# A change to a kernel

A Trainium2 kernel in raw Bass. Each change is traced through the code before it is run; then its result is given, and at the end why.

## The inputs

The reference program's inputs, by name, type and shape:

~~~text
x: float32 [4, 256, 256]
ctx_2048: float32 [4, 256, 256]
itok_BxS_13_99985: int32 [4, 256]
L0_attn_Wq: float32 [256, 256]
L0_attn_Wk: float32 [256, 256]
L0_attn_Wv: float32 [256, 256]
L0_attn_Wo: float32 [256, 256]
L0_xattn_gamma: float32 []
L0_ffn_w_up: float32 [512, 256]
L0_ffn_w_down: float32 [256, 512]
L1_attn_Wq: float32 [256, 32, 64]
L1_attn_bq: float32 [32, 64]
L1_attn_Wk: float32 [256, 8, 64]
L1_attn_bk: float32 [8, 64]
L1_attn_Wv: float32 [256, 8, 64]
L1_attn_bv: float32 [8, 64]
L1_attn_Wo: float32 [32, 64, 256]
L1_attn_bo: float32 [256]
L1_attn_sinks: float32 [32]
L1_ffn_gate_w: float32 [32, 256]
L1_ffn_Wg: float32 [32, 256, 96]
L1_ffn_Wu: float32 [32, 256, 96]
L1_ffn_Wd: float32 [32, 96, 256]
L1_ffn_cWg: float32 [16, 256, 128]
L1_ffn_cWu: float32 [16, 256, 128]
L1_ffn_cWd: float32 [16, 128, 256]
~~~

## The kernel

This version passes the check below. Parts that the changes do not touch are left out, as marked.

~~~python
import numpy as np
import concourse.bass as bass
from concourse import mybir
from contextlib import ExitStack
F32 = mybir.dt.float32
F32R = mybir.dt.float32r
BF16 = mybir.dt.bfloat16
U32 = mybir.dt.uint32
ALU = mybir.AluOpType
ACT = mybir.ActivationFunctionType
AX = mybir.AxisListType
B, S, D = 4, 256, 256
P = 128
NT = B * S // P
KD = D // P
H0, DK0 = 16, 16
HX, DX = 8, 32
I0 = 512
H1, HKV, D1 = 32, 8, 64
NQ1, NKV1 = H1 * D1, HKV * D1
NE, INTER = 32, 96
NC, CINTER = 16, 128
TOPK = 4
# ... lines 24 to 26 left out
NSORT = (NT * P + B * (P - 1)) // P
# ... lines 28 to 32 left out
MAGIC = 12582912.0
# ... lines 34 to 38 left out
class Chain:
    def __init__(self, eng, sem):
        self.eng, self.sem, self.n = eng, sem, 0
    def link(self, ins):
        self.n += 1
        ins.then_inc(self.sem, 1)
        self.eng.wait_ge(self.sem, self.n)
class Store:
    def __init__(self, nc, stack, passing=True):
        self.nc, self.stack, self.passing = nc, stack, passing
    def sb(self, name, shape, dt=F32):
        return self.stack.enter_context(self.nc.sbuf_tensor(name, shape, dt))
    def ps(self, name, shape, dt=F32):
        return self.stack.enter_context(self.nc.psum_tensor(name, shape, dt))
    spent = []
    def sem(self, name):
        sem = self.nc.alloc_semaphore(name)
        if self.passing:
            Store.spent.append(sem)
        return sem
# ... lines 59 to 64 left out
        self.groups, self.rows, self.q, self.k, self.v, self.out, self.merged = groups, rows, q, k, v, out, merged
def head_attention(nc, c, name, heads, *, mask=None, scale=1.0, sinks=None, new_sinks=()):
    slots = 2 * heads.groups
    R = heads.rows
    LT = 2
    with ExitStack() as stack:
        st = Store(nc, stack)
# ... lines 72 to 84 left out
        shifted = st.sem(name + "_shifted")
# ... lines 86 to 88 left out
        normed = st.sem(name + "_normed")
# ... lines 90 to 92 left out
        mixed = st.sem(name + "_mixed")
        stored = st.sem(name + "_stored")
# ... lines 95 to 151 left out
        def _(dve):
            def peak(t):
                dve.wait_ge(scored, t + 1)
                if mask is not None:
                    need(dve, expd, 4 * (t - 1))
                    for n in range(4):
                        first = sinks(t // 2, 2 * (t % 2) + n // 2, 1) if sinks is not None else 3.0e38
# ... lines 159 to 192 left out
        def _(act):
            def exps(t):
# ... lines 195 to 198 left out
                for n in range(4):
                    act.wait_ge(maxed, 4 * t + n + 1)
                    src = Sm[:, t % 2, n, 0:width] if mask is not None else psS[:, 2 * (t % 2) + n // 2, n % 2, :]
                    nc.scalar.activation(Pr[:, t % 4, n, :], src, ACT.Exp, bias=nm[:, t % 2, n:n + 1],
                                         scale=scale if mask is None else -1.0,
# ... lines 204 to 215 left out
        def _(pool):
            def sink(t):
                need(pool, expd, 4 * (t - 1))
                first = sinks(t // 2, 2 * (t % 2), 2)
                pool.tensor_copy(Sm[:, t % 2, :, S].rearrange("p (u t) -> p u t", u=2),
                                 first.unsqueeze(2).to_broadcast([P, 2, 2])).then_inc(sunk, 1)
            def norm(t):
                pool.wait_ge(recip, t + 1)
                p = Pr[:, t % 4, :, 0:S]
                pool.tensor_tensor(p, p, rd[:, t % 2, :].unsqueeze(2).to_broadcast([P, 4, S]),
                                   ALU.mult).then_inc(normed, 1)
# ... lines 227 to 233 left out
class Norm:
    def __init__(self, nc, consts, st, name, R=None):
        self.nc = nc
        self.R = st.sb(name + "_R", [P, NT, D]) if R is None else R
        self.stats = st.sb(name + "_stats", [P, NT, 6])
        self.mv = st.sb(name + "_mv", [P, NT, 2])
        self.std = st.sb(name + "_std", [P, NT])
        self.rstd = st.sb(name + "_rstd", [P, NT])
# ... lines 242 to 245 left out
        self.normed = st.sem(name + "_normed")
    def begin(self, dve):
        self.chain = Chain(dve, self.chain_sem)
    def stat(self, t, last=None):
        self.chain.link(self.nc.vector.bn_stats(self.stats[:, t, :], self.R[:, t, :]))
        done = self.nc.vector.bn_aggr(self.mv[:, t, :], self.stats[:, t, :])
        if t == NT - 1 if last is None else last:
            done.then_inc(self.has_var, 1)
# ... lines 254 to 260 left out
    def root(self, act):
        act.wait_ge(self.has_var, 1)
        self.nc.scalar.activation(self.std[:, :], self.mv[:, :, 1], ACT.Sqrt,
                                  bias=self.eps[:, 0:1]).then_inc(self.has_std, 1)
    def apply(self, dve, out):
        dve.wait_ge(self.has_std, 1)
        self.chain.link(self.nc.vector.reciprocal(self.rstd[:, :], self.std[:, :]))
        for t in range(NT):
            self.nc.vector.tensor_scalar(out[:, t, :], self.R[:, t, :], self.mv[:, t, 0:1],
                                         self.rstd[:, t:t + 1], ALU.subtract,
                                         ALU.mult).then_inc(self.normed, 1)
def staggered(stages, count=NT):
    for time in range(count + len(stages) - 1):
        for s in reversed(range(len(stages))):
            if 0 <= time - s < count and stages[s] is not None:
                stages[s](time - s)
class Ternary:
    def __init__(self, st):
        self.TU = st.sb("TU", [P, KD, I0], BF16)
        self.TD = st.sb("TD", [P, I0 // P, D], BF16)
        self.scale = st.sb("w_scale", [P, 2])
def project_0(nc, c, XT, W0, QT, KT, V, WU, WD, identb, ternary, loads, load_w0, load_rest):
    QK = 4 * P
    with ExitStack() as stack:
        st = Store(nc, stack)
        ps = st.ps("p0_ps", [P, 2, 512])
        psV = st.ps("p0_psV", [P, 2, 512])
# ... lines 288 to 291 left out
        wtmp = st.sb("p0_wtmp", [P, 2, 1024])
        wabs = st.sb("p0_wabs", [P, 2])
        winv = st.sb("p0_winv", [P, 2])
# ... lines 295 to 300 left out
        v_made = st.sem("p0_v_made")
        v_kept = st.sem("p0_v_kept")
        w_abs = st.sem("p0_w_abs")
        w_mean = st.sem("p0_w_mean")
        order = st.sem("p0_dve")
# ... lines 306 to 310 left out
        def _(pe):
            def turn(t):
                pe.wait_ge(roped, 2 * t + 2)
                need(pe, kept, t - 1)
                for a in range(2):
                    rows = padded[:, t % 2, a].rearrange("p h d -> p (h d)")
                    for g in range(4):
                        last = nc.tensor.transpose(psT[:, t % 2, a, g * P:(g + 1) * P],
                                                   rows[:, g * P:(g + 1) * P], c["ident"])
                last.then_inc(turned, 1)
            pe.wait_ge(loads["w0"], 16)
            for t in range(NT):
                pe.wait_ge(loads["xT%d" % (t // 4)], 16)
                need(pe, rot, 3 * (t - 1))
                for k in range(KD):
                    last = nc.tensor.matmul(ps[:, t % 2, :], XT[:, k, t * P:(t + 1) * P], W0[:, k, 0:QK],
# ... lines 327 to 332 stand in the diff
                last.then_inc(v_made, 1)
# ... lines 334 to 345 stand in the diff
                dve.wait_ge(made, t + 1)
                need(dve, roped, 2 * (t - 1))
                nc.vector.tensor_tensor(T1[:, t % 2, :].rearrange("p (r j) -> p r j", j=8),
                                        ps[:, t % 2, :].rearrange("p (r j) -> p r j", j=8),
                                        c["cos0"][:, t % 2, :].unsqueeze(1).to_broadcast([P, 64, 8]),
                                        ALU.mult).then_inc(rot, 1)
                out = T2[:, t % 2, :].rearrange("p (a e h j) -> p e a h j", a=2, e=2, h=H0)
                src = ps[:, t % 2, :].rearrange("p (a e h j) -> p e a h j", a=2, e=2, h=H0)
                for e in range(2):
                    nc.vector.tensor_tensor(
                        out[:, e], src[:, 1 - e],
                        c["sin0"][:, t % 2, e, :].unsqueeze(1).unsqueeze(1).to_broadcast([P, 2, H0, 8]),
                        ALU.mult).then_inc(rot, 1)
                if t == 3:
                    dve.wait_ge(loads["wff"], 32)
# ... lines 361 to 380 stand in the diff
            pool.memset(V[:], 0.0).then_inc(cleared, 1)
            pool.wait_ge(cleared, 1)
# ... lines 383 to 393 left out
        def _(act):
# ... lines 395 to 403 left out
            for t in range(NT):
                act.wait_ge(v_made, t + 1)
                out = V.rearrange("p (b g) k (h d) -> p b g k h d", g=4, h=4)[:, t // 2, :, t % 2, :, 0:DK0]
                nc.scalar.activation(out, psV[:, t % 2, 0:D].rearrange("p (g h d) -> p g h d", g=4, h=4),
                                     ACT.Copy).then_inc(v_kept, 1)
# ... lines 409 to 411 left out
class Layer0Plan:
    LAG = 2
    def __init__(self):
        order = (("self", 0), ("self", 1), ("self", 2), ("self", 3), ("cross", 0), ("cross", 1), ("cross", 2),
# ... lines 416 to 434 left out
def layer_0(nc, c, X, QT, KT, V, AT, WO0, CTX, CT, GM, loads):
# ... lines 436 to 438 left out
    with ExitStack() as stack:
        st = Store(nc, stack)
        R = st.sb("l0_R", [P, NT, D])
# ... lines 442 to 449 left out
        mv = st.sb("l0_mv", [P, 2, NT, 2])
        var = st.sb("l0_var", [P, 2, NT])
        rstd = st.sb("l0_rstd", [P, 2, NT])
# ... lines 453 to 462 left out
        def _(pe):
            def score(t):
# ... lines 465 to 470 left out
                for qt in range(2):
                    for u in range(2):
                        n = 2 * (t % 2) + u
                        rows = slice(n * 32, (n + 1) * 32)
# ... lines 475 to 482 left out
            def turn(t):
                pe.wait_ge(s["normed"], t + 1)
# ... lines 485 to 491 left out
                            last = nc.tensor.transpose(psT[:, u, at:at + P], p, c["ident"])
                        else:
                            last = nc.tensor.matmul(psT[:, u, at:at + P], p, c["ident"], start=True, stop=True)
                    last.then_inc(s["turned"], 1)
            def mix(t):
# ... lines 497 to 504 left out
                for n in range(4):
                    rows = slice(n * 32, (n + 1) * 32)
# ... lines 507 to 541 left out
        def _(dve):
# ... lines 543 to 575 left out
                    nc.vector.tensor_copy(AT[:, 4 * b + g, :], psO[:, unit % 2, 0:S]).then_inc(s["stored"], 1)
# ... lines 577 to 586 left out
            def take(i):
# ... lines 588 to 591 left out
                nc.vector.tensor_tensor(R[:, 2 * b:2 * b + 2, :], psO[:, unit % 2, :].rearrange("p (t d) -> p t d", t=2),
                                        X[:, 2 * b:2 * b + 2, :], ALU.add).then_inc(s["stored"], 1)
                dve.wait_ge(s["stored"], unit + 1)
# ... lines 595 to 603 left out
            def apply(which, b):
                dve.wait_ge(s["has_rstd"], roots.index((which, b)) + 1)
                for t in (2 * b, 2 * b + 1):
                    nc.vector.tensor_scalar(X[:, t, :], R[:, t, :], mv[:, which, t, 0:1], rstd[:, which, t:t + 1],
                                            ALU.subtract, ALU.mult).then_inc(s["cross_x" if which else "self_x"], 1)
# ... lines 609 to 631 left out
        def _(act):
            def exps(t):
                need(act, s["turned"], 2 * (t - 3))
                need(act, s["recip"], t - 1)
                for n in range(4):
                    act.wait_ge(s["maxed"], 4 * t + n + 1)
                    n_keys = plan.keys(t, n % 2)
                    nc.scalar.activation(Pr[:, t % 4, n, 0:n_keys], Sm[:, t % 2, n, 0:n_keys], ACT.Exp,
                                         bias=nm[:, t % 2, n:n + 1], scale=-1.0, accum_out=den[:, t % 2, n:n + 1]).then_inc(s["expd"], 1)
            def keep(t):
                act.wait_ge(s["turned"], 2 * t + 1)
                i = t // 2
                if i >= 2:
                    act.wait_ge(s["mixed"], plan.unit[i - 2] + 1)
# ... lines 646 to 653 left out
        def _(pool):
            link = Chain(pool, s["rooted"]).link
            def norm(t):
# ... lines 657 to 664 left out
                last.then_inc(s["normed"], 1)
            def root(n):
                which, b = roots[n]
                pool.wait_ge(s["has_var"], n + 1)
                tiles = slice(2 * b, 2 * b + 2)
# ... lines 670 to 685 left out
        self.index = st.sb("or_index", [P, NSORT, 2], U32)
        self.owner = st.sb("or_owner", [1, NOWN], mybir.dt.int32)
def output_1(nc, c, X, QT, WO1, BO1, TOK, order, unsorted, stored, W_in, w_in, loads):
    with ExitStack() as stack:
        st = Store(nc, stack)
        E = B
# ... lines 692 to 695 left out
        ln = Norm(nc, c, st, "o1")
# ... lines 697 to 702 left out
        first = st.sb("or_first", [P, E])
# ... lines 704 to 710 left out
        in_place = st.sb("or_in_place", [P, NT, P], F32R)
        number = st.sb("or_number", [P, NSORT])
        empty = st.sb("or_empty", [P, NSORT])
# ... lines 714 to 726 stand in the diff
                pe.wait_ge(s["own"], 1)
                mine = own.rearrange("p t e -> p (t e)")
                nc.tensor.matmul(psR[:, 0:NT * E], c["before"], mine, start=True, stop=True)
                nc.tensor.matmul(psR[:, NT * E:2 * NT * E], c["ones"], mine, start=True,
                                 stop=True).then_inc(s["ranked"], 1)
            def invert():
                pe.wait_ge(s["owned"], 1)
                nc.tensor.matmul(psN[0:1, 0:NOWN], owner[:, 0:1], c["ident"][0:NOWN, 0:NOWN],
# ... lines 735 to 754 left out
        def _(pool):
            pool.wait_ge(s["located"], 1)
            pool.tensor_tensor(in_tile[:, :, :], in_tile[:, :, :].bitcast(F32),
                               c["pairs"][:, 0:NT].unsqueeze(2).to_broadcast([P, NT, NSORT + 1]),
                               ALU.mult).then_inc(s["numbered"], 1)
        @block.vector
        def _(dve):
# ... lines 762 to 766 left out
            def own_experts():
# ... lines 768 to 775 left out
                nc.vector.tensor_tensor(own[:, :, :], ge[:, :, 0:E], ge[:, :, 1:E + 1],
                                        ALU.subtract).then_inc(s["own"], 1)
# ... lines 778 to 807 left out
                link(nc.vector.tensor_scalar(over[:, :], end[0:NOWN, :], c["pairs"][0:NOWN, 0:1], None, ALU.is_lt))
# ... lines 809 to 831 left out
            for t in range(NT):
                dve.wait_ge(s["made"], t + 1)
                nc.vector.tensor_tensor(ln.R[:, t, :], ps[:, t % 4, 0:D], X[:, t, :],
                                        ALU.add).then_inc(s["taken"], 1)
                dve.wait_ge(s["taken"], t + 1)
                ln.stat(t)
# ... lines 838 to 840 left out
                    indices()
            ln.apply(dve, X)
# ... lines 843 to 848 stand in the diff
        TU, TD, wsc = ternary.TU, ternary.TD, ternary.scale
        xt = st.sb("ff_xt", [P, KD, P])
# ... lines 851 to 853 left out
        hr = st.sb("ff_hr", [P, I0])
        h = st.sb("ff_h", [P, I0])
# ... lines 856 to 875 left out
        ln = Norm(nc, c, st, "ff")
# ... lines 877 to 879 left out
        ident, identb = c["ident"], c["identb"]
# ... lines 881 to 948 left out
        def _(act):
# ... lines 950 to 954 left out
            def round1(t):
                act.wait_ge(s["q1"], t + 1)
                need(act, s["q1T"], t)
                nc.scalar.activation(q1b[:, :], q1[:, :], ACT.Copy, bias=-MAGIC).then_inc(s["q1b"], 1)
# ... lines 959 to 963 left out
            def relu(t):
                act.wait_ge(s["up"], t + 1)
                nc.scalar.activation(hr[:, :], psU[:, :], ACT.Relu,
                                     scale=dq[:, 0, t:t + 1]).then_inc(s["hr"], 1)
# ... lines 968 to 1053 left out
def project_1(nc, c, X, W1, BQK, BV, QT, KT, V, loads):
    PAIRS1 = HKV // 4 + HKV
    with ExitStack() as stack:
        st = Store(nc, stack)
        XT = st.sb("p1_XT", [P, KD, NT * P])
        T = st.sb("p1_T", [P, 2, 4, 512])
        E = st.sb("p1_E", [P, 3, 2, 512])
        ps = st.ps("p1_ps", [P, 3, 2, 512])
        psX = st.ps("p1_psX", [P, KD, 2 * P])
        psV = st.ps("p1_psV", [P, 512])
# ... lines 1064 to 1071 left out
        v_kept = st.sem("p1_v_kept")
# ... lines 1073 to 1088 left out
        def move(queue, e, moved):
            for i, (n, g) in enumerate(jobs):
                queue.wait_ge(roped, 2 * i + 1 + e)
# ... lines 1092 to 1142 left out
        def _(dve):
            def value(t):
                dve.wait_ge(v_made, t + 1)
                out = V.rearrange("p (v b) k d -> p v b k d", b=B)[:, :, t // 2, t % 2, :]
                nc.vector.tensor_tensor(out, psV.rearrange("p (v d) -> p v d", v=HKV),
                                        BV.rearrange("p (v d) -> p v d", v=HKV), ALU.add).then_inc(v_kept, 1)
# ... lines 1149 to 1165 left out
        def _(pool):
            for i in range(len(jobs)):
                pool.wait_ge(turned, i + 1)
                need(pool, moved_e[i % 3], landed(i - 3))
                pool.tensor_tensor(E[:, i % 3, 0, :], T[:, i % 2, 0, :], T[:, i % 2, 2, :],
                                   ALU.subtract).then_inc(roped, 1)
# ... lines 1172 to 1178 stand in the diff
        xg = st.sb("te_xg", [P, NSORT, D])
        xt = st.sb("te_xt", [P, 2, KD, P])
        sg = st.sb("te_sg", [P, 2, D])
# ... lines 1182 to 1185 left out
        R = st.sb("te_R", [P, NT, D + 2])
        std = st.sb("te_std", [P, NT])
        rstd = st.sb("te_rstd", [P, NT])
# ... lines 1189 to 1194 left out
        psL = st.ps("te_psL", [P, 512])
        gathered = [st.sem("te_gathered%d" % k) for k in range(NSORT)]
        back = [st.sem("te_back%d" % g) for g in range(G)]
# ... lines 1198 to 1214 stand in the diff
                    in_offset=bass.IndirectOffsetOnAxis(ap=order.index[:, k, 0:1], axis=0),
                    bounds_check=NT * P - 1, oob_is_err=True).then_inc(gathered[k], 16)
            for k in range(NSORT):
                pool.wait_ge(s["mixed"], k + 1)
                pool.indirect_dma_start(
                    out=mixed, out_offset=bass.IndirectOffsetOnAxis(ap=order.index[:, k, 1:2], axis=0),
# ... lines 1221 to 1223 left out
        def _(pe):
# ... lines 1225 to 1236 left out
            def x_turn(k):
                pe.wait_ge(gathered[k], 16)
# ... lines 1239 to 1259 left out
            def z_turn(g):
                pe.wait_ge(s["normed"], 2 * g + 2)
                need(pe, s["zt"], g - 1)
                for t in range(2):
                    for kk in range(KD):
                        last = nc.tensor.transpose(psX[:, g % 2, (2 * t + kk) * P:(2 * t + kk + 1) * P],
                                                   X[:, 2 * g + t, kk * P:(kk + 1) * P], c["ident"][:, :])
                last.then_inc(s["zT"], 1)
            def logit(g):
                pe.wait_ge(s["zt"], g + 1)
                if g == 0:
                    pe.wait_ge(loads["gate"], 16)
                for t in range(2):
                    for kk in range(KD):
# ... lines 1274 to 1280 stand in the diff
                act.wait_ge(s["xT"], k + 1)
                need(act, s["h"], k - 1)
                nc.scalar.activation(xt[:, k % 2], psX[:, k % 2, 0:D].rearrange("p (k t) -> p k t", k=KD),
# ... lines 1284 to 1294 left out
            def root(g):
                act.wait_ge(back[g], 16)
                nc.scalar.activation(std[:, 2 * g:2 * g + 2], R[:, 2 * g:2 * g + 2, D + 1], ACT.Sqrt,
                                     bias=c["eps"][:, 0:1]).then_inc(s["std"], 1)
# ... lines 1299 to 1305 left out
            for g in range(G):
                act.dma_start(R[:, 2 * g:2 * g + 2, :],
                              mixed[g * 2 * P:(g + 1) * 2 * P].rearrange("(t p) d -> p t d", p=P)
                              ).then_inc(back[g], 16)
# ... lines 1310 to 1318 left out
            act.wait_ge(s["logits"], G)
# ... lines 1320 to 1324 left out
        def _(dve):
            def gated(k):
                dve.wait_ge(s["sg"], k + 1)
                need(dve, s["aT"], k - 1)
                nc.vector.tensor_tensor(a[:, k % 2, :], psH[:, k % 2, 0:D], sg[:, k % 2, :],
                                        ALU.mult).then_inc(s["a"], 1)
            def take(k):
# ... lines 1332 to 1335 left out
                nc.vector.bn_stats(stats[:, k, :], y[:, k, 0:D]).then_inc(s["stat"], 1)
                dve.wait_ge(s["stat"], k + 1)
                nc.vector.bn_aggr(y[:, k, D:D + 2], stats[:, k, :]).then_inc(s["mixed"], 1)
            staggered([None, gated, None, take], NSORT)
            for g in range(G):
                pair = slice(2 * g, 2 * g + 2)
                dve.wait_ge(back[g], 16)
                dve.wait_ge(s["std"], g + 1)
                nc.vector.reciprocal(rstd[:, pair], std[:, pair]).then_inc(s["rstd"], 1)
                dve.wait_ge(s["rstd"], g + 1)
                for t in range(2 * g, 2 * g + 2):
                    nc.vector.tensor_scalar(X[:, t, :], R[:, t, 0:D], R[:, t, D:D + 1], rstd[:, t:t + 1],
                                            ALU.subtract, ALU.mult).then_inc(s["normed"], 1)
def route(nc, c, tiles):
    with ExitStack() as stack:
        st = Store(nc, stack)
# ... lines 1352 to 1354 left out
        top = st.sb("ro_top", [P, NT, 8])
# ... lines 1356 to 1360 left out
        before = st.sb("ro_before", [P, P], BF16)
        ones = st.sb("ro_ones", [P, P], BF16)
        full = st.sb("ro_full", [P, NE])
        ends = st.sb("ro_ends", [P, 2, NE + NE // 2])
        first = st.sb("ro_first", [P, NE])
# ... lines 1366 to 1409 left out
        def _(act):
            nc.scalar.activation(before[:, :], c["before"], ACT.Copy)
            nc.scalar.activation(ones[:, :], c["ones"], ACT.Copy).then_inc(s["bf16"], 1)
            act.wait_ge(s["shift"], 1)
# ... lines 1414 to 1416 left out
        def _(pool):
            for k in range(TOPK):
                which = slice(k * NT, (k + 1) * NT)
                pool.wait_ge(s["located"], k + 1)
                pool.tensor_tensor(in_tile[:, which, :], in_tile[:, which, :].bitcast(F32),
                                   c["pairs"][:, which].unsqueeze(2).to_broadcast([P, NT, NTILE]),
                                   ALU.mult).then_inc(s["numbered"], 1)
        @block.vector
        def _(dve):
# ... lines 1426 to 1442 left out
            nc.vector.tensor_reduce(nmx[:, :], lg[:, :, :], AX.X, ALU.max, negate=True).then_inc(s["shift"], 1)
# ... lines 1444 to 1462 left out
            link(nc.vector.tensor_scalar(over[:, :], end[0:NHALF, :], c["pairs"][0:NHALF, 0:1], None, ALU.is_lt))
# ... lines 1464 to 1488 left out
QSIZE, KSIZE, VSIZE = HKV * 2 * B * S, HKV * B * S, 32 * 2 * D1
class Weights:
    def __init__(self, room, spare):
        c_size = NC * KD * 2 * CINTER
        assert c_size + NE * D == QSIZE and NE * KD * 2 * INTER == KSIZE + VSIZE
        self.c_in = room[:, 0:c_size].rearrange("p (a n) -> p a n", n=2 * CINTER)
        self.w_out = room[:, c_size:QSIZE].rearrange("p (a n) -> p a n", n=D)
        self.w_in = room[:, QSIZE:].rearrange("p (a n) -> p a n", n=2 * INTER)
        self.c_out = spare.rearrange("p (a n) -> p a n", n=D)
        self.room = room
    def sums(self):
# ... lines 1500 to 1510 stand in the diff
        self.chunk = st.sb("ti_chunk", [1, NHALF], mybir.dt.int32)
        self.index = st.sb("ti_index", [P, NTILE, 2], U32)
        self.weight = st.sb("ti_weight", [P, TOPK, NT])
        self.total = st.sb("ti_total", [P, NT])
    def take(self, spare):
# ... lines 1516 to 1522 stand in the diff
        xt = st.sb("ex_xt", [P, 2, KD, P])
        sg = st.sb("ex_sg", [P, 2, INTER + CINTER])
# ... lines 1525 to 1527 left out
        picked = st.sb("ex_picked", [P, TOPK, NT, NE])
        w_in = st.sb("ex_w_in", [P, 2, KD, 2 * INTER])
        c_in = st.sb("ex_c_in", [P, 2, KD, 2 * CINTER])
        w_out = st.sb("ex_w_out", [P, 2, D])
# ... lines 1532 to 1538 stand in the diff
        psD = st.ps("ex_psD", [P, 2, 512])
        summed = (psX[:, 0, 0:D], psX[:, 1, 0:D], psG[:, 0, 0:D])
        gathered = [st.sem("ex_gathered%d" % i) for i in range(4)]
        scattered = [st.sem("ex_scattered%d" % i) for i in range(4)]
        s = {n: st.sem("ex_" + n) for n in (
# ... lines 1544 to 1550 stand in the diff
        block = stack.enter_context(nc.Block())
        def owner_of(owners, engine, table, count, half):
            at = half - half % 8
# ... lines 1554 to 1559 left out
            return k - lag if 0 <= k - lag < NTILE else None
        @block.gpsimd
        def _(pool):
# ... lines 1563 to 1568 stand in the diff
                    pool.indirect_dma_start(
                        out=xg[:, k % 4, :], out_offset=None, in_=rows,
                        in_offset=bass.IndirectOffsetOnAxis(ap=tiles.index[:, k, 0:1], axis=0),
                        bounds_check=NT * P - 1, oob_is_err=True).then_inc(gathered[k % 4], 16)
                j = lagging(k, LAG)
                if j is not None:
                    pool.wait_ge(s["ycopied"], j + 1)
                    pool.indirect_dma_start(
# ... lines 1577 to 1602 stand in the diff
            for k in range(NTILE + 3):
                if k < NTILE:
                    held[k] = (owner_of(owners, mybir.EngineType.PE, tiles.owner, NE, 2 * k),
                               owner_of(owners, mybir.EngineType.PE, tiles.chunk, NC, 2 * k))
                    pe.wait_ge(gathered[k % 4], 16 * (k // 4) + 16)
                    need(pe, s["xcopied"], k - 1)
                    for kk in range(KD):
                        last = nc.tensor.transpose(psX[:, k % 2, kk * P:(kk + 1) * P],
                                                   xg[:, k % 4, kk * P:(kk + 1) * P], c["ident"][:, :])
# ... lines 1612 to 1666 left out
            pe.wait_ge(s["spread"], 1)
            for n, t in enumerate(BY_MATRIX):
                pe.wait_ge(came[t], 16)
                nc.tensor.matmul(summed[n], c["ident"], X[:, t, :], start=True, stop=False)
# ... lines 1671 to 1673 left out
                last.then_inc(s["added"], 1)
        @block.scalar
        def _(act):
# ... lines 1677 to 1679 left out
            for k in range(NTILE + 3):
                if k < NTILE:
                    held[k] = owner_of(owners, mybir.EngineType.Activation, tiles.owner, NE, 2 * k + 1)
                    need(act, s["hidden"], k - 1)
                    nc.scalar.activation(w_in[:, k % 2],
                                         W.w_in[:, bass.ds(held[k] * KD, KD), :], ACT.Copy).then_inc(s["w_in"], 1)
# ... lines 1686 to 1696 left out
                if j is not None:
                    need(act, s["downed"], j - 1)
                    nc.scalar.activation(w_out[0:INTER, j % 2, :],
                                         W.w_out[0:INTER, bass.ds(held.pop(j), 1), :].rearrange("p a n -> p (a n)"),
                                         ACT.Copy).then_inc(s["w_out"], 1)
                j = lagging(k, 3)
                if j is not None:
# ... lines 1704 to 1717 stand in the diff
            owners, held = {}, {}
            dve.wait_ge(loads["c_in"], 16)
            dve.wait_ge(loads["c_out"], 16)
            for k in range(NTILE + 3):
                if k < NTILE:
                    held[k] = owner_of(owners, mybir.EngineType.DVE, tiles.chunk, NC, 2 * k + 1)
                    need(dve, s["hidden"], k - 1)
                    nc.vector.tensor_copy(c_in[:, k % 2],
                                          W.c_in[:, bass.ds(held[k] * KD, KD), :]).then_inc(s["c_in"], 1)
                j = lagging(k, 1)
                if j is not None:
# ... lines 1729 to 1732 left out
                    nc.vector.scalar_tensor_tensor(out=a[:, j % 2, 1, :],
                                                   in0=psG[:, j % 2, 2 * INTER + CINTER:2 * (INTER + CINTER)],
                                                   scalar=SMALL_SCALE, in1=sg[:, j % 2, INTER:],
                                                   op0=ALU.mult, op1=ALU.mult).then_inc(s["acted"], 1)
# ... lines 1737 to 1746 left out
            ln.begin(dve)
            link = ln.chain.link
            link(nc.vector.tensor_tensor(picked[:, :, :, :], tiles.sel[:, :, :, :],
                                         tiles.ex[:, :, :].unsqueeze(1).to_broadcast([P, TOPK, NT, NE]), ALU.mult))
# ... lines 1751 to 1794 stand in the diff
             causal=S, window=2 * S, cos1=S, sin1=S, nothing=S, eps=1, power=1, large=1)
def decoder(nc, x, xT, ctx, ctxT, tok, w0, wo0, gamma, wu, wd, had, w1, bqk, bv, wo1, bo1, sinks, gate,
            w_in, w_out, c_in, c_out, table, out):
    stack = ExitStack()
    with stack:
        Store.spent.clear()
        top = Store(nc, stack, passing=False)
        X = top.sb("X", [P, NT, D])
        TB = top.sb("table", [P, sum(TABLE.values())])
        identb = top.sb("identb", [P, P], BF16)
        CT = top.sb("CT", [P, B, KD, D])
        TOK = top.sb("TOK", [P, NT], mybir.dt.int32)
        GM = top.sb("GM", [P, 1])
        order = Order(top)
        tiles = Tiles(top)
        loads = {n: top.sem("load_" + n) for n in (
# ... lines 1811 to 1816 stand in the diff
        pairs = nc.dram_tensor("pairs", (TOPK * NT * P, D), F32, kind="Internal").ap()
        c, at = {}, 0
# ... lines 1819 to 1832 left out
        with ExitStack() as layer0:
# ... lines 1834 to 1839 left out
            ternary = Ternary(l0)
            with ExitStack() as attn0:
# ... lines 1842 to 1846 left out
                with ExitStack() as proj0:
# ... lines 1848 to 1852 left out
                    def load_rest(sp):
# ... lines 1854 to 1863 left out
                        sp.dma_start(CT[:], ctxT.rearrange("b (k p) s -> p (b k) s", p=P)).then_inc(loads["ctxT"], 16)
                        sp.dma_start(HAD[:], had.rearrange("(k p) o -> p k o", p=P)).then_inc(loads["had"], 16)
                        sp.dma_start(TOK[:], tok).then_inc(loads["tok"], 16)
                        sp.dma_start(GM[:], gamma.to_broadcast([P, 1])).then_inc(loads["gamma"], 16)
                        sp.dma_start(SK[:], sinks.to_broadcast([P, H1])).then_inc(loads["sinks"], 16)
                        sp.dma_start(BO1[:], bo1.to_broadcast([P, D])).then_inc(loads["bo1"], 16)
# ... lines 1870 to 1874 left out
        room = ea.sb("room", [P, QSIZE + KSIZE + VSIZE])
        spare = W1.rearrange("p k n -> p (k n)")
        W = Weights(room, spare[:, 0:NC * D])
        with ExitStack() as layer1:
# ... lines 1879 to 1883 left out
            with ExitStack() as proj1:
                BQK = Store(nc, proj1).sb("BQK", [P, 20])
                BV = Store(nc, proj1).sb("BV", [P, NKV1])
                with nc.Block() as block:
                    @block.sync
                    def _(sp):
                        sp.dma_start(BQK[:], bqk).then_inc(loads["bias1"], 16)
                        sp.dma_start(BV[:], bv.to_broadcast([P, NKV1])).then_inc(loads["bias1"], 16)
# ... lines 1892 to 1900 left out
            def sinks_of(g, n, count):
                first = (g // B) * 4 + n
# ... lines 1903 to 1910 left out
            output_1(nc, c, X, QT1, WO1, BO1, TOK, order, unsorted, stored, W.w_in, w_in, loads)
        tiles.take(spare[:, NC * D:])
# ... lines 1913 to 1930 stand in the diff
    part = np.arange(P)
    inv0 = f(1.0) / f(10000.0) ** (np.arange(0, DK0, 2, dtype=f) / f(DK0))
# ... lines 1933 to 1940 left out
    values = dict(
        ident=np.eye(P), ones=np.ones((P, P)),
        slots=np.tile(np.arange(P), (P, 1)), before=part[:, None] < part,
        pairs=np.arange(TOPK * NT) * P + part[:, None] + 1,
# ... lines 1945 to 1954 left out
def arrays_of(inputs):
# ... lines 1956 to 1960 left out
    flat = lambda a: a.reshape(D, -1)
# ... lines 1962 to 1993 left out
~~~

## The check

Each version is built for the chip and then run in the instruction-level simulator with its race detector on. The run must end, and the outputs must be finite and agree with the reference within bounds. A version can fail by a data race, a semaphore race, a deadlock, NaN or inf, wrong values, a read of memory that it has not written, or a refusal by the build. The simulator fills memory that was never written with NaN and refuses most reads of bytes that still belong to an earlier tile.

## Change 1, to the kernel above

~~~diff
--- before.py
+++ after.py
@@ -327,6 +327,13 @@
                                             start=(k == 0), stop=(k == KD - 1))
                 last.then_inc(made, 1)
                 need(pe, v_kept, t - 1)
+                if t == 6:
+                    pe.wait_ge(w_abs, 1)
+                    pe.wait_ge(v_kept, t)
+                    nc.tensor.matmul(psV[:, 1, D:D + 2], c["ones"], wabs[:, :], start=True,
+                                     stop=True).then_inc(w_mean, 1)
+                if t == 7:
+                    pe.wait_ge(order, 1)
                 for k in range(KD):
                     last = nc.tensor.matmul(psV[:, t % 2, 0:D], XT[:, k, t * P:(t + 1) * P], W0[:, k, QK:QK + D],
                                             start=(k == 0), stop=(k == KD - 1))
@@ -334,12 +341,26 @@
                 if t > 0:
                     turn(t - 1)
             turn(NT - 1)
-            pe.wait_ge(w_abs, 1)
-            pe.wait_ge(v_kept, NT)
-            nc.tensor.matmul(psV[:, 0, 0:2], c["ones"], wabs[:, :], start=True, stop=True).then_inc(w_mean, 1)
         @block.vector
         def _(dve):
             flat = [WU.rearrange("p k n -> p (k n)"), WD.rearrange("p k n -> p (k n)")]
+            link = Chain(dve, order).link
+            def scale_weights():
+                dve.wait_ge(w_mean, 1)
+                link(nc.vector.tensor_scalar(ternary.scale[:, :], psV[:, 1, D:D + 2], 1.0 / (D * I0), 1e-5,
+                                             ALU.mult, ALU.max))
+                link(nc.vector.reciprocal(winv[:, :], ternary.scale[:, :]))
+                for j in range(2):
+                    last = nc.vector.tensor_scalar(wtmp[:, j, :], flat[j], winv[:, j:j + 1], 1.0, ALU.mult, ALU.min)
+                link(last)
+            def clip_weights():
+                for j in range(2):
+                    last = nc.vector.tensor_scalar(wtmp[:, j, :], wtmp[:, j, :], -1.0, MAGIC, ALU.max, ALU.add)
+                link(last)
+            def round_weights():
+                for j in range(2):
+                    out = (ternary.TU, ternary.TD)[j][:, :, :].rearrange("p k n -> p (k n)")
+                    nc.vector.tensor_scalar(out, wtmp[:, j, :], MAGIC, None, ALU.subtract)
             dve.wait_ge(loads["consts"], 16)
             nc.vector.tensor_copy(identb[:], c["ident"])
             for t in range(NT):
@@ -361,20 +382,11 @@
                     for j, w in enumerate(flat):
                         last = nc.vector.tensor_reduce(wabs[:, j:j + 1], w, AX.X, ALU.add, apply_absolute_value=True)
                     last.then_inc(w_abs, 1)
-            link = Chain(dve, order).link
-            dve.wait_ge(w_mean, 1)
-            link(nc.vector.tensor_scalar(ternary.scale[:, :], psV[:, 0, 0:2], 1.0 / (D * I0), 1e-5,
-                                         ALU.mult, ALU.max))
-            link(nc.vector.reciprocal(winv[:, :], ternary.scale[:, :]))
-            for j in range(2):
-                last = nc.vector.tensor_scalar(wtmp[:, j, :], flat[j], winv[:, j:j + 1], 1.0, ALU.mult, ALU.min)
-            link(last)
-            for j in range(2):
-                last = nc.vector.tensor_scalar(wtmp[:, j, :], wtmp[:, j, :], -1.0, MAGIC, ALU.max, ALU.add)
-            link(last)
-            for j in range(2):
-                out = (ternary.TU, ternary.TD)[j][:, :, :].rearrange("p k n -> p (k n)")
-                nc.vector.tensor_scalar(out, wtmp[:, j, :], MAGIC, None, ALU.subtract)
+                if t == 6:
+                    scale_weights()
+                if t == 7:
+                    clip_weights()
+                    round_weights()
         @block.gpsimd
         def _(pool):
             pool.memset(padded[:], 0.0)
@@ -714,13 +726,14 @@
         s = {n: st.sem("o1_" + n) for n in ("made", "taken", "own", "ranked", "owned", "located", "placed",
                                            "numbered", "rowed", "ordered")}
         block = stack.enter_context(nc.Block())
+        def keep_rows(queue, t):
+            queue.wait_ge(ln.normed, t + 1)
+            queue.dma_start(unsorted[t * P:(t + 1) * P], X[:, t, :]).then_inc(stored, 16)
         @block.sync
         def _(sp):
             sp.dma_start(W_in, w_in).then_inc(loads["w_in"], 16)
-            for g in range(NT // 2):
-                sp.wait_ge(ln.normed, 2 * g + 2)
-                sp.dma_start(unsorted[g * 2 * P:(g + 1) * 2 * P].rearrange("(t p) d -> p t d", p=P),
-                             X[:, 2 * g:2 * g + 2, :]).then_inc(stored, 16)
+            for t in range(0, NT, 2):
+                keep_rows(sp, t)
         @block.tensor
         def _(pe):
             def rank():
@@ -843,6 +856,8 @@
         @block.scalar
         def _(act):
             ln.root(act)
+            for t in range(1, NT, 2):
+                keep_rows(act, t)
 def feed_forward_0(nc, c, X, HAD, ternary, loads):
     with ExitStack() as stack:
         st = Store(nc, stack)
@@ -1172,7 +1187,7 @@
                 need(pool, moved_o[i % 3], landed(i - 3))
                 pool.tensor_tensor(E[:, i % 3, 1, :], T[:, i % 2, 3, :], T[:, i % 2, 1, :],
                                    ALU.add).then_inc(roped, 1)
-def token_experts(nc, c, X, CT, GW, tiles, order, load_weights, loads, unsorted, stored, mixed, rows):
+def token_experts(nc, c, X, CT, GW, tiles, order, load_weights, loads, unsorted, stored, mixed, rows, in_rows):
     with ExitStack() as stack:
         st = Store(nc, stack)
         G = NT // 2
@@ -1198,17 +1213,16 @@
         scattered = st.sem("te_scattered")
         s = {n: st.sem("te_" + n) for n in ("xT", "xt", "h", "sg", "a", "aT", "at", "down", "taken", "stat", "mixed",
                                            "std", "rstd", "normed", "zT", "zt", "logits")}
-        in_rows = st.sem("te_in_rows")
         block = stack.enter_context(nc.Block())
         @block.sync
         def _(sp):
-            load_weights(sp, gathered, back)
-            sp.wait_ge(s["normed"], NT)
-            sp.dma_start(rows.rearrange("(t p) d -> p t d", p=P), X[:]).then_inc(in_rows, 16)
-            sp.wait_ge(in_rows, 16)
+            def hand_over(sp):
+                sp.wait_ge(s["normed"], NT)
+                sp.dma_start(rows.rearrange("(t p) d -> p t d", p=P), X[:]).then_inc(in_rows, 16)
+            load_weights(sp, gathered, hand_over)
         @block.gpsimd
         def _(pool):
-            pool.wait_ge(stored, 16 * G)
+            pool.wait_ge(stored, 16 * NT)
             for k in range(NSORT):
                 pool.indirect_dma_start(
                     out=xg[:, k, :], out_offset=None, in_=unsorted,
@@ -1274,7 +1288,7 @@
                         last = nc.tensor.matmul(psL[:, (2 * g + t) * NE:(2 * g + t + 1) * NE], zT[:, g % 2, t, kk, :],
                                                 GW[:, kk, :], start=(kk == 0), stop=(kk == KD - 1))
                 last.then_inc(s["logits"], 1)
-            staggered([z_turn, logit], G)
+            staggered([z_turn, None, logit], G)
         @block.scalar
         def _(act):
             def keep_xt(k):
@@ -1500,11 +1514,14 @@
         n = NT * TOPK * D
         return (self.room[:, 0:n].rearrange("p (t k d) -> p t k d", t=NT, k=TOPK),
                 self.room[:, n:n + NT * D].rearrange("p (t d) -> p t d", t=NT))
+    def diagonals(self):
+        n = len(BY_MATRIX) * TOPK * P
+        return self.room[:, NT * (TOPK + 2) * D:NT * (TOPK + 2) * D + n].rearrange("p (n k q) -> p n k q", k=TOPK, q=P)
     def residual(self):
         first = NT * (TOPK + 1) * D
         return self.room[:, first:first + NT * D].rearrange("p (t d) -> p t d", t=NT)
 LAG = 6
-BY_POOL, BY_VECTOR, BY_MATRIX = (1, 3), ((0, 2), (4,)), (5, 6, 7)
+BY_VECTOR, BY_MATRIX = (0, 1, 4, 5, 7), (2, 3, 6)
 class Tiles:
     def __init__(self, st):
         self.owner = st.sb("ti_owner", [1, NHALF], mybir.dt.int32)
@@ -1516,7 +1533,7 @@
         n = NT * NE
         self.lg, self.sc, self.ex = (spare[:, i * n:(i + 1) * n].rearrange("p (t e) -> p t e", t=NT) for i in range(3))
         self.sel = spare[:, 3 * n:(3 + TOPK) * n].rearrange("p (k t e) -> p k t e", k=TOPK, t=NT)
-def experts(nc, c, X, tiles, W, rows, pairs, out, loads):
+def experts(nc, c, X, tiles, W, rows, in_rows, pairs, out, loads):
     with ExitStack() as stack:
         st = Store(nc, stack)
         xg = st.sb("ex_xg", [P, 4, D])
@@ -1532,7 +1549,8 @@
         c_out = st.sb("ex_c_out", [P, 2, D])
         G, Z = W.sums()
         ln = Norm(nc, c, st, "co", R=W.residual())
-        diag = st.sb("co_diag", [P, len(BY_MATRIX), TOPK, P])
+        shift = st.sb("co_shift", [P, NT])
+        diag = W.diagonals()
         psX = st.ps("ex_psX", [P, 2, 512])
         psG = st.ps("ex_psG", [P, 2, 512])
         psA = st.ps("ex_psA", [P, 2, 512])
@@ -1544,7 +1562,7 @@
             "padded",
             "w_in", "c_in", "w_out", "c_out",
             "xturned", "xcopied", "hidden", "gated", "acted", "aturned", "acopied", "downed", "ycopied",
-            "spread", "scaled", "order", "summed", "added")}
+            "weighted", "spread", "scaled", "added", "shifted", "applied")}
         came = [st.sem("co_came%d" % t) for t in range(NT)]
         written = st.sem("co_written")
         view = pairs.rearrange("(k t p) d -> t p k d", k=TOPK, p=P)
@@ -1563,6 +1581,7 @@
             for n in range(2):
                 last = pool.memset(a[:, n, 0, :], 0.0)
             last.then_inc(s["padded"], 1)
+            pool.wait_ge(in_rows, 16)
             for k in range(NTILE + LAG):
                 if k < NTILE:
                     need(pool, s["xturned"], k - 3)
@@ -1577,26 +1596,18 @@
                         out=pairs, out_offset=bass.IndirectOffsetOnAxis(ap=tiles.index[:, j, 1:2], axis=0),
                         in_=y[:, j % 4, :], in_offset=None, bounds_check=TOPK * NT * P - 1,
                         oob_is_err=False).then_inc(scattered[j % 4], 16)
-            link = Chain(pool, s["order"]).link
-            for n, t in enumerate(BY_POOL):
-                pool.wait_ge(s["scaled"], n + 1)
-                for k in range(TOPK):
-                    last = pool.tensor_tensor(ln.R[:, t, :], X[:, t, :] if k == 0 else ln.R[:, t, :],
-                                              G[:, t, k, :], ALU.add)
-                    if k < TOPK - 1:
-                        link(last)
-                last.then_inc(s["summed"], 1)
         @block.sync
         def _(sp):
             for v in range(4):
                 sp.wait_ge(scattered[v], 16 * (NTILE // 4))
             for t in range(NT):
                 sp.dma_start(G[:, t], view[t]).then_inc(came[t], 16)
-            for n in range(2):
-                sp.wait_ge(ln.normed, 4 * n + 4)
-                sp.dma_start(out[4 * n:4 * n + 4].rearrange("t p d -> p t d"),
-                             Z[:, 4 * n:4 * n + 4, :]).then_inc(written, 16)
-            sp.wait_ge(written, 32)
+            for first in range(0, NT, 2):
+                sp.wait_ge(ln.normed, sum(1 for t in BY_VECTOR if t < first + 2))
+                sp.wait_ge(s["applied"], max(1, sum(1 for t in BY_MATRIX if t < first + 2)))
+                sp.dma_start(out[first:first + 2].rearrange("t p d -> p t d"),
+                             Z[:, first:first + 2, :]).then_inc(written, 16)
+            sp.wait_ge(written, 64)
         @block.tensor
         def _(pe):
             held, owners = {}, {}
@@ -1704,14 +1715,18 @@
                     act.wait_ge(s["downed"], j + 1)
                     need(act, scattered[j % 4], 16 * (j // 4))
                     nc.scalar.activation(y[:, j % 4, :], psD[:, j % 2, 0:D], ACT.Copy).then_inc(s["ycopied"], 1)
-            act.wait_ge(s["spread"], 1)
-            for t in BY_POOL:
+            act.wait_ge(s["weighted"], 1)
+            for t in BY_VECTOR:
                 act.wait_ge(came[t], 16)
                 for k in range(TOPK):
                     last = nc.scalar.activation(G[:, t, k, :], G[:, t, k, :], ACT.Copy,
                                                 scale=tiles.weight[:, k, t:t + 1])
                 last.then_inc(s["scaled"], 1)
             ln.root(act)
+            act.wait_ge(s["shifted"], 1)
+            for n, t in enumerate(BY_MATRIX):
+                nc.scalar.activation(Z[:, t, :], summed[n], ACT.Identity, bias=shift[:, t:t + 1],
+                                     scale=ln.rstd[:, t:t + 1]).then_inc(s["applied"], 1)
         @block.vector
         def _(dve):
             dve.wait_ge(s["padded"], 1)
@@ -1751,44 +1766,44 @@
             link(nc.vector.tensor_reduce(tiles.weight[:, :, :], picked[:, :, :, :], AX.X, ALU.add))
             link(nc.vector.tensor_reduce(tiles.total[:, :], tiles.weight.rearrange("p k t -> p t k"), AX.X, ALU.add))
             link(nc.vector.reciprocal(tiles.total[:, :], tiles.total[:, :]))
-            link(nc.vector.tensor_tensor(tiles.weight[:, :, :], tiles.weight[:, :, :],
-                                         tiles.total[:, :].unsqueeze(1).to_broadcast([P, TOPK, NT]), ALU.mult))
-            first = BY_MATRIX[0]
-            nc.vector.tensor_tensor(
-                diag.rearrange("p n k q -> p k n q"),
-                c["ident"].unsqueeze(1).unsqueeze(1).to_broadcast([P, TOPK, len(BY_MATRIX), P]),
-                tiles.weight[:, :, first:first + len(BY_MATRIX)].unsqueeze(3).to_broadcast(
-                    [P, TOPK, len(BY_MATRIX), P]), ALU.mult).then_inc(s["spread"], 1)
-            source = {t: ln.R[:, t, :] for t in range(NT)}
+            nc.vector.tensor_tensor(tiles.weight[:, :, :], tiles.weight[:, :, :],
+                                    tiles.total[:, :].unsqueeze(1).to_broadcast([P, TOPK, NT]),
+                                    ALU.mult).then_inc(s["weighted"], 1)
+            dve.wait_ge(s["weighted"], 1)
+            for n, t in enumerate(BY_MATRIX):
+                last = nc.vector.tensor_tensor(
+                    diag[:, n], c["ident"].unsqueeze(1).to_broadcast([P, TOPK, P]),
+                    tiles.weight[:, :, t].unsqueeze(2).to_broadcast([P, TOPK, P]), ALU.mult)
+            last.then_inc(s["spread"], 1)
+            source = {t: ln.R[:, t, :] for t in BY_VECTOR}
             source.update({t: summed[n] for n, t in enumerate(BY_MATRIX)})
-            def stat(t, last):
+            def stat(t, last=False):
                 link(nc.vector.bn_stats(ln.stats[:, t, :], source[t]))
                 done = nc.vector.bn_aggr(ln.mv[:, t, :], ln.stats[:, t, :])
                 if last:
                     done.then_inc(ln.has_var, 1)
-            for group in BY_VECTOR:
-                for t in group:
-                    dve.wait_ge(came[t], 16)
-                for k in range(TOPK):
-                    for t in group:
-                        last = nc.vector.scalar_tensor_tensor(
-                            out=ln.R[:, t, :], in0=G[:, t, k, :], scalar=tiles.weight[:, k, t:t + 1],
-                            in1=X[:, t, :] if k == 0 else ln.R[:, t, :], op0=ALU.mult, op1=ALU.add)
-                    link(last)
-                for t in group:
-                    stat(t, False)
-            dve.wait_ge(s["summed"], 1)
-            stat(BY_POOL[0], False)
-            dve.wait_ge(s["added"], 1)
-            stat(BY_MATRIX[0], False)
-            dve.wait_ge(s["summed"], 2)
-            stat(BY_POOL[1], False)
-            for n, t in enumerate(BY_MATRIX[1:], 2):
-                dve.wait_ge(s["added"], n)
-                stat(t, n == len(BY_MATRIX))
+            def add(t):
+                dve.wait_ge(s["scaled"], BY_VECTOR.index(t) + 1)
+                link(nc.vector.tensor_tensor(G[:, t, 0:2, :], G[:, t, 0:2, :], G[:, t, 2:4, :], ALU.add))
+                link(nc.vector.tensor_tensor(ln.R[:, t, :], G[:, t, 0, :], X[:, t, :], ALU.add))
+                link(nc.vector.tensor_tensor(ln.R[:, t, :], G[:, t, 1, :], ln.R[:, t, :], ALU.add))
+                stat(t)
+            def added(t, last=False):
+                dve.wait_ge(s["added"], BY_MATRIX.index(t) + 1)
+                stat(t, last)
+            add(0)
+            add(1)
+            added(2)
+            add(4)
+            added(3)
+            add(5)
+            add(7)
+            added(6, last=True)
             dve.wait_ge(ln.has_std, 1)
             link(nc.vector.reciprocal(ln.rstd[:, :], ln.std[:, :]))
-            for t in range(NT):
+            nc.vector.scalar_tensor_tensor(out=shift[:, :], in0=ln.mv[:, :, 0], scalar=-1.0, in1=ln.rstd[:, :],
+                                           op0=ALU.mult, op1=ALU.mult).then_inc(s["shifted"], 1)
+            for t in BY_VECTOR:
                 nc.vector.tensor_scalar(Z[:, t, :], source[t], ln.mv[:, t, 0:1], ln.rstd[:, t:t + 1],
                                         ALU.subtract, ALU.mult).then_inc(ln.normed, 1)
 TABLE = dict(ident=P, ones=P, slots=P, before=P, pairs=TOPK * NT, past=1, cos0=16, sin0=32,
@@ -1811,6 +1826,7 @@
             "x", "xT0", "xT1", "w0", "consts", "ctx", "ctxT", "tok", "gamma", "wo0", "wff", "had", "w1",
             "bias1", "wo1", "sinks", "bo1", "gate", "w_in", "c_in", "w_out", "c_out")}
         stored = top.sem("stored")
+        in_rows = top.sem("in_rows")
         rows = nc.dram_tensor("rows", (NT * P, D), F32, kind="Internal").ap()
         unsorted = nc.dram_tensor("unsorted", (NT * P, D), F32, kind="Internal").ap()
         mixed = nc.dram_tensor("mixed", (NT * P, D + 2), F32, kind="Internal").ap()
@@ -1913,18 +1929,18 @@
         with ExitStack() as moe:
             m = Store(nc, moe)
             GW = m.sb("GW", [P, KD, NE])
-            def load_weights(sp, gathered, back):
+            def load_weights(sp, gathered, hand_over):
                 sp.dma_start(GW[:], gate.rearrange("(k p) e -> p k e", p=P)).then_inc(loads["gate"], 16)
                 for arrived in gathered:
                     sp.wait_ge(arrived, 16)
                 sp.dma_start(W.c_in, c_in).then_inc(loads["c_in"], 16)
-                for arrived in back:
-                    sp.wait_ge(arrived, 16)
+                hand_over(sp)
                 sp.dma_start(W.w_out[0:INTER], w_out).then_inc(loads["w_out"], 16)
                 sp.dma_start(W.c_out, c_out).then_inc(loads["c_out"], 16)
-            token_experts(nc, c, X, CT, GW, tiles, order, load_weights, loads, unsorted, stored, mixed, rows)
+            token_experts(nc, c, X, CT, GW, tiles, order, load_weights, loads, unsorted, stored, mixed, rows,
+                          in_rows)
             route(nc, c, tiles)
-            experts(nc, c, X, tiles, W, rows, pairs, out, loads)
+            experts(nc, c, X, tiles, W, rows, in_rows, pairs, out, loads)
         early.close()
 def constants():
     f = np.float32
~~~

### Trace

**Step 1. Hunks, in order.**
- project_0, PE: the `wabs` matmul moves to t == 6 and targets `psV[:, 1, D:D+2]`; at t == 7 there is a new wait on `order`.
- project_0, DVE: the ternary scaling is split over t == 6 and t == 7; touches `wtmp`, `winv`, `TU`, `TD`.
- output_1: row stores go one tile at a time, even on SP, odd on ACT; semaphore `stored`.
- token_experts: `in_rows` becomes a top semaphore; `hand_over` replaces the `back` waits; pool waits `16 * NT`; PE stagger gains a `None`.
- Weights: `diagonals()` in `room`; `BY_POOL` goes, new `BY_VECTOR`, `BY_MATRIX`.
- experts: `shift`; semaphores `weighted`, `shifted`, `applied`; `in_rows` wait on pool; pool summation removed; SP output in four DMAs; ACT applies the matrix tiles; DVE sums rewritten.
- decoder: `in_rows`, signatures.

**Step 2. Bank 1 of `psV` at t = 6.** `psV` is [P, 2, 512] fp32, so each slot is one 2 KiB bank. Trip 6 uses slot 0; slot 1 last held t = 5. Does the start=True matmul disturb an open group or an unread value? `pe.wait_ge(v_kept, t)` with t = 6 means ACT has copied t = 0..5, so slot 1 is empty and its group closed. The Trainium skill's PSUM page says first_mm clears bits of the whole bank, not data; nothing open is there. At t = 7 the PE writes slot 1 again. `pe.wait_ge(order, 1)` is met only by the first `link`, the DVE `tensor_scalar` that reads `psV[:, 1, D:D + 2]`. ACT touches slot 1 only after v_made 8. No two engines meet in that bank.

**Step 3. Can this cycle?** PE trip 6 needs w_abs, made by DVE at t = 3, and v_kept 6, from v_made 6 of PE trip 5. DVE trip 6 needs made 7, which PE increments before its new waits; then w_mean from PE trip 6. PE trip 7 needs rot 18 (DVE trips 0..5), increments made 8, then waits order 1 from DVE trip 6. DVE trip 7 needs made 8, already given. roped for DVE trip 7 is 12, i.e. t = 0..5, whose padded slots need earlier turns; turn(5) runs in PE trip 6. The lines of pool and ACT in between are partly left out, but every printed edge points backward. `wtmp` is linked between scale and clip, and between clip and round.

**Step 4. Row stores.** `keep_rows` waits normed t+1 and stores 128 rows; four on SP, four on ACT, 8 × 16 = 128. Pool waits `16 * NT` = 128. Could another set of increments meet it? 128 is the full total, so all eight have landed. ACT's wait follows `ln.root(act)`, which DVE's `apply` needs first; no cycle. X is overwritten in token_experts only after `back`, which follows the mixed rows, the gathers and so this wait.

**Step 5. hand_over.** SP waits normed 8, and each normed pair follows `dve.wait_ge(back[g], 16)`, so the removed `back` waits are implied. The rows DMA then may outlive the block: it reads X, which no later printed line writes, and writes `rows`, whose reader is guarded by `pool.wait_ge(in_rows, 16)` before the first gather. `in_rows` is allocated in `top`, outside the spent list. Nothing in that block waits for w_out, so no loop arises.

**Step 6. Stagger.** PE order becomes z0, z1, l0, z2, l1, z3, l2, l3. z2 needs zt ≥ 1, already required by l0. `zT[:, g % 2]` has two slots; even if filling slot 0 again waits for l0, that precedes z2. Closed.

**Step 7. Where do the diagonals lie?** The offset is 8·6·256 = 12288, length 3·4·128 = 1536, so 12288..13824 of 28672. G is 0..8192, Z 8192..10240, R 10240..12288: disjoint from these. But `w_out` spans 8192..16384, so the diagonals cover expert rows (12288 − 8192)/256 = 16 to 21. Before, `diag` had its own buffer. DVE writes it after `weighted`, without a `came` wait. Can ACT or PE still be reading `W.w_out`?

**Step 8. Following that.** ACT copies `W.w_out[..., bass.ds(held.pop(j), 1), :]` with only `need(act, s["downed"], j - 1)`; no printed line makes DVE wait for the last of these. DVE's last printed tile work needs the gating of the last tile, which reads hidden products that the PE issues after most of the down products; lines 1737 to 1746 are left out. So the last one or two tiles may be unordered with the diagonal write. The access is one expert row of 256 words at a runtime index. `over`, a compare `is_lt` of ends against positions, suggests owners that rise with the tile number, so final tiles would hold the highest experts, near 31 at 16128..16384, beyond 13824. Experts 16 to 21 would fall in the middle tiles, ordered through the tile pipeline. A conflict needs the last tiles to own 16 to 21, or a detector that takes the whole indexed range. The risk remains, not a shown overlap.

**Step 9. ACT scaling and DVE sums.** ACT waits weighted, then came[t] for 0, 1, 4, 5, 7, scales four slices, increments scaled. DVE add(t) waits index+1: 1, 2, 3, 4, 5, matching. It folds [P, 2, 256], then two linked adds; came follows all four `scattered` totals, so R's bytes are free by then. `added(t)` waits 1 for t = 2, 2 for 3, 3 for 6, matching PE's order. Banks: psX 0, psX 1, psG 0, one per matrix tile, so DVE statistics on one bank never meet PE writes on another. All eight tiles get statistics, and has_var comes with tile 6, the last.

**Step 10. Apply.** shift = −mean·rstd, with rstd linked before. ACT waits shifted and computes `rstd·x + shift`, which equals (x − mean)·rstd. ScalarE may read PSUM and take [P, 1] scale and bias; DVE by then reads only R. Identity is in every table set, so no function is missing.

**Step 11. Output.** SP waits (normed, applied): (2, 1), (2, 2), (4, 2), (5, 3). normed runs 0, 1, 4, 5, 7, so 4 covers tile 5 and 5 covers 7; applied 2 covers 2 and 3, 3 covers 6. Four DMAs make 64, as waited. The pool's removed summing leaves no waiter on `summed` in printed lines.

**Step 12. Weighing.** The riskiest access is the diagonal write over expert rows 16 to 21 of `w_out`; it rests on rising owners, which put the final reads elsewhere, rather than on a printed wait. All other counts close. The forecast is a pass, with a data race on those bytes as the main alternative.

Verdict before the run: it passes the check (chance of passing: 72 in 100).

### Result

The version passed the check. It also gave the right result on a Trainium2 chip.

## Why change 1 passed

A near version failed with a data race:

~~~text
PsumBankConflict: PSUM bank conflict (core 0): DVE READ(p0_psV) and the earlier PE WRITE(p0_psV) both use PSUM bank 3, partitions 0-31, and nothing orders them: the earlier instruction is PE instruction #57 and engine DVE is only synchronized with PE instructions through #55.
Prior Instruction I-147 :  PE Matmult out=[dt.float32@p0_psV_set+512:[[1024, 128], [1, 256]]] in=[dt.float32@W0_set+1280:[[1536, 128], [1, 256]], dt.float32@XT_set+1664:[[2048, 128], [1, 128]]] start_tensor_calc=False stop_tensor_calc=True tile_size=(128, 128) tile_position=(0, 0)  update:S[p0_v_made]++1
[cut]
~~~

From that version to this one:

~~~diff
--- before.py
+++ after.py
@@ -328,6 +328,7 @@
                 last.then_inc(made, 1)
                 need(pe, v_kept, t - 1)
-                if t == 5:
+                if t == 6:
                     pe.wait_ge(w_abs, 1)
+                    pe.wait_ge(v_kept, t)
                     nc.tensor.matmul(psV[:, 1, D:D + 2], c["ones"], wabs[:, :], start=True,
                                      stop=True).then_inc(w_mean, 1)
@@ -382,6 +383,9 @@
                         last = nc.vector.tensor_reduce(wabs[:, j:j + 1], w, AX.X, ALU.add, apply_absolute_value=True)
                     last.then_inc(w_abs, 1)
-                if t >= 5:
-                    (scale_weights, clip_weights, round_weights)[t - 5]()
+                if t == 6:
+                    scale_weights()
+                if t == 7:
+                    clip_weights()
+                    round_weights()
         @block.gpsimd
         def _(pool):
~~~

The easiest place to break is slot 1 of `psV`. It holds `psV[:, 1, D:D + 2]`, which DVE reads, and also the value products of odd tiles; 512 fp32 make it one 2 KiB bank. The Trainium skill's PSUM page lets no two engines use one bank and quadrant at once, even at disjoint columns, and the message applies the same rule.

The near version issued the `wabs` product at `if t == 5:`. That trip's own value products, `psV[:, t % 2, 0:D]`, followed into slot 1 with nothing behind DVE's read. The message fits: `p0_psV_set+512` is slot 1, and `XT_set+1664` is 1024 + 5·128, so k = 1 and t = 5. DVE knew PE only through #55, likely the `wabs` product; #57 is the second value product after it. The message names DVE's read only by its tensor; likely it is the one in `scale_weights`.

At `if t == 6:` the values go to slot 0. The next write to slot 1 is trip 7, held by `pe.wait_ge(order, 1)`, which DVE's read of the means raises. The other side is closed by `pe.wait_ge(v_kept, t)`: `need(pe, v_kept, t - 1)` asks for 5 copies, tiles 0 to 4, while slot 1 holds tile 5. The near version on a chip: not run.

The trace in hindsight. The forecast was right. Step 2 decided it: six copies before the means product, then `order` before trip 7, which closes the bank that failed in the near version. 

Step 3 rests partly on left-out pool and ACT lines. Step 8 rests on left-out lines and on a guess about owners, "owners that rise with the tile number". The result settles that the checked run met no race on the diagonals over rows 16 to 21 of `w_out`; whether a left-out wait or the owners of this input kept them apart stays open, and other inputs were not run. The rearranged waits, the pairing of the sums and the `ACT.Identity` apply in steps 4 to 11 are borne out by the pass.

To carry over. When a matmul result borrows free columns of a double-buffered PSUM bank, find by slot parity the previous reader and the next writer of that bank, and check for a wait against each, since disjoint columns do not separate two engines.
